# A change to a kernel

A Trainium2 kernel in Tile for eight cores. Each change is traced through the code before it is run; then its result is given, and at the end why.

## The inputs

From the reference program:

~~~python
kernel_name = 'mk_macaron_d1_jaxref_r8_df53ac'
_drawn_inputs = setup_float32
def setup_float32(seed: int=0):
    np.random.seed(seed)
    _w = jnp.asarray
    def _L0_attn_setup():
        import jax, jax.numpy as jnp
        import numpy as np
        B, T, D, H = (64, 64, 128, 128)
        key = jax.random.key(0)
        k1, k2, k3 = jax.random.split(key, 3)
        scale = 0.02
        return {'x': jax.random.normal(k1, (B, T, D), dtype=jnp.float32), 'Wi': jax.random.normal(k2, (H, D), dtype=jnp.float32) * scale, 'bi': jnp.zeros((H,), dtype=jnp.float32), 'Wh': jax.random.normal(k3, (H, H), dtype=jnp.float32) * scale, 'bh': jnp.zeros((H,), dtype=jnp.float32)}
    _L0_attn_in = _L0_attn_setup()
    def _L0_ffn_setup():
        import jax, jax.numpy as jnp
        import numpy as np
        B, T, D, E = (4, 128, 128, 8)
        HD = 4 * D
        key = jax.random.key(0)
        k1, k2, k3, k4 = jax.random.split(key, 4)
        std = 0.5 * D ** (-0.5)
        bound = 3.0 ** 0.5 * std
        x = jax.random.normal(k1, (B, T, D), dtype=jnp.float32)
        router_w = jax.random.normal(k2, (E, D), dtype=jnp.float32) * 0.02
        expert_fc = jax.random.uniform(k3, (E, D, HD), dtype=jnp.float32, minval=-bound, maxval=bound)
        expert_proj = jax.random.normal(k4, (E, D, HD), dtype=jnp.float32) * 0.02
        return {'x': x, 'router_w': router_w, 'expert_fc': expert_fc, 'expert_proj': expert_proj}
    _L0_ffn_in = _L0_ffn_setup()
    _d = {'L0_attn_x': _L0_attn_in['x'], 'L0_attn_Wi': _L0_attn_in['Wi'], 'L0_attn_bi': _L0_attn_in['bi'], 'L0_attn_Wh': _L0_attn_in['Wh'], 'L0_attn_bh': _L0_attn_in['bh'], 'L0_ffn_router_w': _L0_ffn_in['router_w'], 'L0_ffn_expert_fc': _L0_ffn_in['expert_fc'], 'L0_ffn_expert_proj': _L0_ffn_in['expert_proj']}
    _x0 = _d['L0_attn_x']
    _d['L0_attn_x'] = jax.random.normal(jax.random.fold_in(jax.random.key(0), 1), (16, 512, 128), dtype=_x0.dtype)
    del _x0
    return _d
def setup_float32(seed=0):
    import zlib
    import numpy as np
    out = dict(_drawn_inputs(seed))
    spreads = {'L0_attn_bi': (0.0, 0.1), 'L0_attn_bh': (0.0, 0.1)}
    factors = {}
    for name, (base, spread) in spreads.items():
        noise = np.random.default_rng([zlib.crc32(name.encode()), seed]).standard_normal(out[name].shape)
        drawn = base * np.exp(spread * noise) if base else spread * noise
        out[name] = jnp.asarray(drawn.astype(out[name].dtype))
    for name, factor in factors.items():
        out[name] = (out[name] * factor).astype(out[name].dtype)
    return out
def setup_inputs():
    return {k: jnp.asarray(v).astype(jnp.bfloat16) for k, v in setup_float32(0).items()}
~~~

## The kernel

This version passes the check below.

~~~python
import numpy as np
import ml_dtypes
import concourse.bass as bass
import concourse.tile as tile
from concourse import mybir
from concourse.replica_groups import PhysicalAddress, get_dma_mask_from_physical, logical_to_physical_core_id
F32 = mybir.dt.float32
F16 = mybir.dt.float16
BF = mybir.dt.bfloat16
A = mybir.AluOpType
ACT = mybir.ActivationFunctionType
X = mybir.AxisListType.X
ENG = mybir.EngineType
E = 8
CAP = 64
SWEEPS = 4
LIMITS = (0.5, 0.5, 0.6 ** 8, CAP, 2048.5)
LEAD = 2.0
def input_shard_spec():
    return {"L0_attn_x": (("core_a", "core_b", "hbm"), None, None)}
def _consts():
    bf = ml_dtypes.bfloat16
    p = np.arange(128)
    u = []
    u.append(np.eye(128).astype(bf).view(np.uint16))
    u.append((p[:, None] < p[None, :]).astype(bf).view(np.uint16))
    u.append(np.eye(128).astype(np.float16).view(np.uint16))
    u.append(np.tile((np.arange(32) % 8 * 64)[None], (128, 1)).astype(bf).view(np.uint16))
    u.append((np.arange(8)[None] * 64 + p[:, None] % 64).astype(np.float16).view(np.uint16))
    return np.ascontiguousarray(np.concatenate(u, axis=1)).view(bf)
def pe(n, k=1):
    return k * (n * 0.000513 + 0.003)
def act(n, ap=0):
    return 0.05 + n * 0.000834 + 0.093 * ap
def dve(n, speed=1, ptr=0):
    return 0.066 + n / (960.0 * speed) + 0.06 * ptr
URGENCY = {}
WARM = (20.0, 47.0, 0.7)
class Order:
    LAT = {"P": 0.2, "A": 0.14, "V": 0.15, "G": 0.15, "D": 0.0, "Q": 1.5}
    def __init__(self, banks):
        self.ops, self.keys, self.last_w, self.last_r = [], [], {}, {}
        self.banks = banks
        self.users = {}
        self.bank = {}
    def op(self, eng, cost, fn, r=(), w=(), bonus=0.0):
        bonus += URGENCY.get(" ".join(k for k in map(str, w[0] if isinstance(w[0], tuple) else w[:1])), 0.0) if w else 0.0
        alts = eng if isinstance(eng, tuple) else ((eng, cost),)
        i = len(self.ops)
        deps = set()
        for k in r:
            deps.update(self.last_w.get(k, ()))
        for k in w:
            deps.update(self.last_w.get(k, ()))
            deps.update(self.last_r.get(k, ()))
        for k in r:
            self.last_r.setdefault(k, []).append(i)
        for k in w:
            self.last_w[k], self.last_r[k] = [i], []
        tiles = []
        for k in list(r) + list(w):
            if isinstance(k, tuple) and k[0] in self.banks:
                u = k[:2]
                if u not in tiles:
                    tiles.append(u)
                if i not in self.users.setdefault(u, []):
                    self.users[u].append(i)
        deps.discard(i)
        self.ops.append([alts, fn, deps, tiles, bonus])
        self.keys.append((tuple(r), tuple(w)))
        return i
    def run(self):
        n = len(self.ops)
        succ = [[] for _ in range(n)]
        for i, o in enumerate(self.ops):
            for d in o[2]:
                succ[d].append(i)
        cp = [0.0] * n
        for i in range(n - 1, -1, -1):
            alts = self.ops[i][0]
            c = min(a[1] for a in alts)
            lat = self.LAT[alts[0][0]]
            cp[i] = c + max([cp[s] + lat for s in succ[i]], default=0.0)
        prio = [cp[i] + self.ops[i][4] for i in range(n)]
        free = {e: 0.0 for e in "PAVGQ"}
        end, who = [None] * n, [None] * n
        slot_user = {c: [None] * k for c, k in self.banks.items()}
        todo = set(range(n))
        order = []
        wrote, read = [0.0, 0.0], [0.0, 0.0]
        def touches(i, e):
            keys = self.keys[i][1] if e == "P" else self.keys[i][0]
            b = []
            for k in keys:
                if isinstance(k, tuple) and k[0] == "o" and k[1] != -1:
                    b.append(k[3])
                elif isinstance(k, tuple) and (len(k) == 2 and k[0] in ("lg", "pos") or k[0] in ("l1", "l2")):
                    b.append(k[-1])
                elif k in ("sm04", "tot", "most", "sum") or isinstance(k, tuple) and k[0] == "cnt":
                    b.append(0)
            return b
        def slot_for(u, taken=()):
            if u in self.bank:
                return self.bank[u], 0.0
            best = None
            for s, v in enumerate(slot_user[u[0]]):
                if (u[0], s) in taken:
                    continue
                if v is None:
                    t = 0.0
                elif any(end[i] is None for i in self.users[v]):
                    continue
                else:
                    t = max(end[i] for i in self.users[v]) + 0.15
                if best is None or t < best[1]:
                    best = (s, t)
            return best
        touch = [touches(i, o[0][0][0]) for i, o in enumerate(self.ops)]
        while todo:
            cand = []
            for i in todo:
                alts, fn, deps, tiles, _ = self.ops[i]
                if any(end[d] is None for d in deps):
                    continue
                t0, ok, taken = 0.0, True, set()
                for u in tiles:
                    b = slot_for(u, taken)
                    if b is None:
                        ok = False
                        break
                    taken.add((u[0], b[0]))
                    t0 = max(t0, b[1])
                if not ok:
                    continue
                for e, c in alts:
                    if e == "D":
                        cand.append((c, c, i, e, c))
                        continue
                    t = t0
                    for d in deps:
                        lat = 0.0 if (who[d] == e and e in "PA") else 2.0 if e == "Q" else self.LAT[who[d]]
                        t = max(t, end[d] + lat)
                    for b in touch[i]:
                        t = max(t, read[b] + 0.15 if e == "P" else wrote[b] + 0.2)
                    s = max(t, free[e])
                    cand.append((s, s + c, i, e, c))
            assert cand, "no operation can be scheduled"
            best = {}
            for s, f, i, e, c in cand:
                if i not in best or f < best[i][1]:
                    best[i] = (s, f, i, e, c)
            cand = list(best.values())
            m = min(c[0] for c in cand)
            pick = max((c for c in cand if c[0] <= m + 0.05), key=lambda c: prio[c[2]])
            if pick[3] != "D":
                urgent = [c for c in cand if c[3] == pick[3] and c[0] < pick[0] + 0.25 and prio[c[2]] > prio[pick[2]] + 1.0]
                if urgent:
                    pick = max(urgent, key=lambda c: prio[c[2]])
            s, f, i, e, c = pick
            for u in self.ops[i][3]:
                if u not in self.bank:
                    self.bank[u] = slot_for(u)[0]
                    slot_user[u[0]][self.bank[u]] = u
            if e != "D":
                free[e] = f
            end[i], who[i] = f, e
            for b in touch[i]:
                if e == "P":
                    wrote[b] = max(wrote[b], f)
                else:
                    read[b] = max(read[b], f)
            todo.remove(i)
            order.append((s, len(order), i, e))
            self.sched = order
            self.fin = end
        order.sort()
        last, extra = 0.0, []
        for s, k, i, e in order:
            if e == "P":
                if WARM[0] < last < WARM[1]:
                    extra += [(last + 0.067 * (m + 1), -1, None, e) for m in range(int(WARM[2] * (s - last) / 0.067))]
                last = end[i]
        order = sorted(order + extra, key=lambda o: o[:2])
        return [(self.ops[i][1] if i is not None else self.filler, e) for s, _, i, e in order], max(end)
def kernel(tc: tile.TileContext, ins: dict, outs: list) -> None:
    nc = tc.nc
    V, G, S, T = nc.vector, nc.gpsimd, nc.scalar, nc.tensor
    xin = ins["L0_attn_x"].rearrange("b (p j) d -> b p (j d)", j=4)
    Wi, Wh = ins["L0_attn_Wi"], ins["L0_attn_Wh"]
    bi, bh = ins["L0_attn_bi"], ins["L0_attn_bh"]
    rw, fc, pj = ins["L0_ffn_router_w"], ins["L0_ffn_expert_fc"], ins["L0_ffn_expert_proj"]
    out = outs[0]
    ctab = _consts()
    NC = ctab.shape[1]
    cdram = nc.inline_tensor(ctab, name="ctab")
    O = Order({"h": 2, "y": 2, "b": 2, "o": 1})
    slow = []
    bufs = {}
    def op(eng, cost, fn, r=(), w=(), bonus=0.0):
        if slow:
            fn(eng[0][0] if isinstance(eng, tuple) else eng)
        else:
            O.op(eng, cost, fn, r=r, w=w, bonus=bonus)
    with tc.sbuf_pool(name="sb", bufs=1) as sb, tc.psum_pool(name="ps", bufs=1) as ps:
        def buf(shape, dt, name):
            if not slow:
                return sb.tile(shape, dt, name=name)
            key = "s" + name[:-1]
            if key not in bufs:
                bufs[key] = sb.tile(shape, dt, name=key)
            return bufs[key]
        phys = {c: [ps.tile([128, 512], F32, name=f"p{c}{k}") for k in range(2)] for c in "hyb"}
        os_ = ps.tile([128, 1024], F32, name="os")
        def P32(u):
            return phys[u[0]][O.bank.setdefault(u, len(O.bank) % 2)]
        def copy(e, out_, in_):
            if e == "A":
                S.copy(out=out_, in_=in_)
            else:
                V.tensor_copy(out=out_, in_=in_)
        def P16(u):
            return P32(u)[:, 0:256].bitcast(BF)
        def small(b, k):
            o_ = 256 + 512 * b + 32 * k
            return os_[:, o_:o_ + 32]
        chk = os_[:, 416:512]
        xs_ = [buf([128, 4, 128], BF, f"x{b}") for b in range(2)]
        xTs = [buf([128, 512], BF, f"xT{b}") for b in range(2)]
        xtr = ins["L0_attn_x"]
        rwn = buf([128, 8], BF, "rwn")
        cst = buf([128, NC], BF, "cst")
        fcn = [buf([128, 2, 512], BF, f"fcn{q}") for q in range(4)]
        pjT = [buf([128, 4, 4, 128], BF, f"pjT{q}") for q in range(2)]
        WiTn = buf([128, 128], BF, "WiTn")
        WhTn = buf([128, 128], BF, "WhTn")
        bias2 = buf([128, 2], BF, "bias2")
        nc.sync.dma_start_transpose(out=xTs[0][:].unsqueeze(1), in_=xtr[0])
        S.dma_start(out=rwn[:], in_=rw.rearrange("e d -> d e"))
        S.dma_start(out=cst[:], in_=cdram[:])
        S.dma_start(out=xs_[0][:].rearrange("p j d -> p (j d)"), in_=xin[0])
        for q in range(2):
            nc.sync.dma_start(out=fcn[q][:], in_=fc[2 * q:2 * q + 2].rearrange("e d h -> d e h"))
        nc.sync.dma_start_transpose(out=xTs[1][:].unsqueeze(1), in_=xtr[1])
        nc.sync.dma_start(out=xs_[1][:].rearrange("p j d -> p (j d)"), in_=xin[1])
        for q in range(2, 4):
            nc.sync.dma_start(out=fcn[q][:], in_=fc[2 * q:2 * q + 2].rearrange("e d h -> d e h"))
        for q in range(2):
            nc.sync.dma_start_transpose(out=pjT[q][:].rearrange("p c e d -> p c (e d)"),
                                        in_=pj[4 * q:4 * q + 4].rearrange("e d h -> (e d) h"))
        nc.sync.dma_start_transpose(out=WiTn[:].unsqueeze(1), in_=Wi[:, :])
        nc.sync.dma_start_transpose(out=WhTn[:].unsqueeze(1), in_=Wh[:, :])
        nc.sync.dma_start(out=bias2[:, 0:1], in_=bi[:].unsqueeze(1))
        nc.sync.dma_start(out=bias2[:, 1:2], in_=bh[:].unsqueeze(1))
        arrive = {"xT0": 2.7, "rwn": 3.2, "cst": 3.5, "fcn0": 4.3, "x0": 4.7, "fcn1": 5.5, "xT1": 6.0, "x1": 6.3,
                  "fcn2": 7.1, "fcn3": 7.9, "pjT0": 9.7, "pjT1": 11.8, "WiTn": 12.2, "WhTn": 13.4, "bias2": 14.6}
        for k, t in arrive.items():
            op("D", t, lambda e: None, w=[k])
        ident, upper = cst[:, 0:128], cst[:, 128:256]
        identh = cst[:, 256:384].bitcast(F16)
        base = cst[:, 384:416]
        pid8 = cst[:, 416:424].bitcast(F16)
        wz = buf([128, 512], BF, "wz")
        iot = buf([128, 512], F16, "iot")
        code = buf([128, E, 256], F16, "code")
        ones = buf([128, 128], BF, "ones")
        mhalf = buf([128, 4], F32, "mhalf")
        lim = buf([128, 5], F32, "lim")
        bad = buf([128, 3], BF, "bad")
        hit = buf([128, 5], F32, "hit")
        flag = buf([128, 16], F32, "flag")
        flags = buf([16, 8, 16], F32, "flags")
        anyf = buf([16, 1], mybir.dt.int32, "anyf")
        again = [buf([128, 8, 4, 128], BF, f"again{b}") for b in range(2)]
        s1 = buf([128, 128], BF, "s1")
        s2 = buf([128, 128], F32, "s2")
        sq8 = buf([128, 1], F32, "sq8")
        cen = buf([128, 128], BF, "cen")
        H = [[buf([128, 514], BF, f"H{b}{i}") for i in range(3)] for b in range(2)]
        rwc = buf([128, 8], F32, "rwc")
        mean = buf([128, 128], BF, "mean")
        rwT = buf([128, 16], BF, "rwT")
        fcs = buf([128, E, 512], BF, "fcs")
        bias = buf([128, 1], F32, "bias")
        wT = buf([128, 128], BF, "wT")
        WiT, WhT = wT[:], WhTn[:]
        op("V", 0.3, lambda e: V.memset(wz[:], 0.0), w=["wz"], bonus=99)
        op("A", 1.4, lambda e: S.activation(out=wz[:, 0:4], in_=wz[:, 4:8], func=ACT.Tanh), r=["wz"], w=["tables"], bonus=99)
        for k in range(18):
            op("P", 0.22, lambda e: T.matmul(phys["y"][1][:, 0:256], lhsT=wz[:, 8:136], rhs=wz[:, 136:392], start=True, stop=True),
               r=["wz"], w=["warm"], bonus=20)
        def pool_consts(e):
            G.iota(iot[:], pattern=[[1, 512]], base=0, channel_multiplier=0, allow_small_or_imprecise_dtypes=True)
            G.memset(ones[:], 1.0)
            G.memset(mean[:], 1.0 / 128)
            G.memset(mhalf[:], -0.5)
            G.memset(flag[:], 0.0)
            for k, v in enumerate(LIMITS):
                G.memset(lim[:, k:k + 1], v)
            for hb in H[0] + H[1]:
                G.memset(hb[:, 0:2], 0.0)
        op("G", 0.9, pool_consts, w=["iot", "ones", "mean", "mhalf", "hz", "lim"], bonus=99)
        op("G", 1.9, lambda e: G.tensor_copy(out=code[:], in_=pid8.unsqueeze(2).to_broadcast([128, E, 256])),
           r=["cst"], w=["code"])
        op("P", 0.05, lambda e: T.matmul(small(0, 4)[:, 0:8], lhsT=mean[:], rhs=rwn[:], start=True, stop=True),
           r=["mean", "rwn"], w=["sm04"])
        op("V", 0.08, lambda e: V.tensor_tensor(out=rwc[:], in0=rwn[:], in1=small(0, 4)[:, 0:8], op=A.subtract),
           r=["sm04", "rwn"], w=["rwc"])
        op("V", 0.07, lambda e: V.tensor_copy(out=rwT[:, 0:8], in_=rwc[:]), r=["rwc"], w=["rwT"])
        op("V", 0.08, lambda e: V.tensor_tensor(out=rwT[:, 8:16], in0=rwc[:], in1=rwT[:, 0:8], op=A.subtract),
           r=["rwc", "rwT"], w=["rwT"])
        op("V", 0.1, lambda e: V.tensor_scalar(out=cen[:], in0=ident, scalar1=1.0 / 128, scalar2=None, op0=A.subtract),
           r=["cst"], w=["cen"])
        for e_ in range(E):
            u = ("h", f"fc{e_}")
            op("P", pe(512) * 1.5, lambda e, u=u, x=e_: T.matmul(P32(u)[:], lhsT=cen[:], rhs=fcn[x // 2][:, x % 2, :],
                                                                 start=True, stop=True),
               r=["cen", f"fcn{e_ // 2}"], w=[u])
            def ev(e, u=u, x=e_):
                if e == "A":
                    S.copy(out=fcs[:, x, :], in_=P32(u)[:])
                else:
                    V.tensor_copy(out=fcs[:, x, :], in_=P32(u)[:])
            op((("A", act(512)), ("V", dve(512))), 0, ev, r=[u], w=[("fcs", e_)])
        op("V", 0.07, lambda e: V.tensor_tensor(out=bias[:], in0=bias2[:, 0:1], in1=bias2[:, 1:2], op=A.add),
           r=["bias2"], w=["bias"])
        u = ("b", "wT")
        op("P", pe(128), lambda e, u=u: T.matmul(P32(u)[:, 0:128], lhsT=cen[:], rhs=WiTn[:], start=True, stop=True),
           r=["cen", "WiTn"], w=[u])
        op("A", act(128), lambda e, u=u: S.copy(out=wT[:], in_=P32(u)[:, 0:128]), r=[u], w=["wT"])
        u1, u2 = ("b", "n1"), ("b", "n2")
        op("P", pe(128), lambda e: T.matmul(P32(u1)[:, 0:128], lhsT=WhTn[:], rhs=WhTn[:], start=True, stop=True),
           r=["WhTn"], w=[u1], bonus=-30)
        op("A", act(128), lambda e: S.copy(out=s1[:], in_=P32(u1)[:, 0:128]), r=[u1], w=["s1"], bonus=-30)
        op("P", pe(128), lambda e: T.matmul(P32(u2)[:, 0:128], lhsT=s1[:], rhs=s1[:], start=True, stop=True),
           r=["s1"], w=[u2], bonus=-30)
        op("A", act(128) + 0.1, lambda e: S.activation(out=s2[:], in_=P32(u2)[:, 0:128], func=ACT.Square,
                                                       accum_out=sq8[:]), r=[u2], w=["sq8"], bonus=-30)
        op("G", 0.1, lambda e: G.tensor_copy(out=bad[:, 2:3], in_=sq8[:]), r=["sq8"], w=["bad2"], bonus=-30)
        def stats(src, kr, b, n, bon, times):
            st = buf([128, 4, 6], F32, f"st{n}{b}")
            mv = buf([128, 4, 2], F32, f"mv{n}{b}")
            ve = buf([128, 4], F32, f"ve{n}{b}")
            for j in range(4):
                op("V", 0.202, lambda e, j=j: V.bn_stats(out=st[:, j, :], in_=src[:, j, :]), r=[kr(j)], w=[("st", n, b, j)],
                   bonus=bon)
            def ag(e):
                for j in range(4):
                    V.bn_aggr(out=mv[:, j, :], in_=st[:, j, :])
            op("V", 0.35, ag, r=[("st", n, b, j) for j in range(4)], w=[("mv", n, b)], bonus=bon)
            op("V", 0.07, lambda e: V.tensor_scalar(out=ve[:], in0=mv[:, :, 1], scalar1=1e-5, scalar2=times, op0=A.add,
                                                     op1=A.mult),
               r=[("mv", n, b)], w=[("ve", n, b)], bonus=bon)
            return ve, ("ve", n, b)
        def exact_ffn(src, lg, b, n, into=None):
            mx = buf([128, 4], F32, f"mx{b}")
            c8 = buf([128, 8], F32, f"c8{b}")
            oh = buf([128, 4, 8], F32, f"oh{b}")
            r2 = buf([128, 4], F32, f"r2{b}")
            sT = buf([128, 512], BF, f"sT{b}")
            hT = buf([128, 4, 512], BF, f"hT{b}")
            acc = buf([128, 4, 128], F32, f"acc{b}")
            def wide(v):
                return v[:].unsqueeze(2).to_broadcast([128, 4, 8])
            G.iota(c8[:], pattern=[[-1, 8]], base=8, channel_multiplier=0, allow_small_or_imprecise_dtypes=True)
            V.tensor_reduce(out=mx[:], in_=lg, axis=X, op=A.max)
            V.tensor_tensor(out=oh[:], in0=lg, in1=wide(mx), op=A.is_ge)
            V.tensor_tensor(out=oh[:], in0=oh[:], in1=c8[:].unsqueeze(1).to_broadcast([128, 4, 8]), op=A.mult)
            V.tensor_reduce(out=mx[:], in_=oh[:], axis=X, op=A.max)
            V.tensor_tensor(out=oh[:], in0=oh[:], in1=wide(mx), op=A.is_equal)
            ve, _ = stats(src, lambda j: None, b, "x", 0.0, 2.0)
            V.reciprocal(out=r2[:], in_=ve[:])
            V.tensor_tensor(out=oh[:], in0=oh[:], in1=wide(r2), op=A.mult)
            z = ("b", f"sT{b}")
            for j in range(4):
                T.transpose(P16(z)[:, j * 128:(j + 1) * 128], src[:, j, :], ident)
            S.copy(out=sT[:], in_=P16(z))
            V.tensor_copy(out=acc[:], in_=src)
            for x in range(E):
                for c in range(4):
                    u = phys["h"][c % 2]
                    T.matmul(u[:], lhsT=fcs[:, x, c * 128:(c + 1) * 128], rhs=sT[:], start=True, stop=True)
                    S.activation(out=hT[:, c, :], in_=u[:], func=ACT.Relu)
                    V.tensor_tensor(out=hT[:, c, :], in0=hT[:, c, :], in1=hT[:, c, :], op=A.mult)
                u = phys["y"][x % 2]
                for j in range(4):
                    jj = slice(j * 128, (j + 1) * 128)
                    for c in range(4):
                        T.matmul(u[:, jj], lhsT=hT[:, c, jj], rhs=pjT[x // 4][:, c, x % 4, :], start=(c == 0), stop=(c == 3))
                    V.scalar_tensor_tensor(out=acc[:, j, :], in0=u[:, jj], scalar=oh[:, j, x:x + 1], in1=acc[:, j, :],
                                           op0=A.mult, op1=A.add)
            if into is None:
                into = buf([128, 4, 128], BF, f"res{n}{b}")[:]
            V.tensor_copy(out=into, in_=acc[:])
            return into
        def ffn(src, kr, lg, klg, b, n, bon):
            def K(*a):
                return a + (n, b)
            def o_(*a, **k):
                return op(*a, bonus=bon, **k)
            mx = buf([128, 4], F32, f"mx{n}{b}")
            oh = buf([128, 4, 8], BF, f"oh{n}{b}")
            sl = buf([128, 4, 8], F32, f"sl{n}{b}")
            slot = buf([128, 4], F32, f"slot{n}{b}")
            r2 = buf([128, 4], F32, f"r2{n}{b}")
            o_("V", 0.1, lambda e: V.tensor_reduce(out=mx[:], in_=lg, axis=X, op=A.max), r=[klg], w=[K("mx")])
            o_("V", 0.1, lambda e: V.tensor_tensor(out=oh[:], in0=lg, in1=mx[:].unsqueeze(2).to_broadcast([128, 4, 8]),
                                                   op=A.is_ge), r=[klg, K("mx")], w=[K("oh")])
            pos = small(b, 1)
            def rank(e):
                oh2 = oh[:].rearrange("p j e -> p (j e)")
                T.matmul(pos[:, 0:16], lhsT=ident, rhs=base[:, 0:16], start=True, stop=False)
                T.matmul(pos[:, 0:16], lhsT=upper, rhs=oh2[:, 0:16], start=False, stop=True)
                T.matmul(pos[:, 16:32], lhsT=ident, rhs=base[:, 16:32], start=True, stop=False)
                T.matmul(pos[:, 16:32], lhsT=upper, rhs=oh2[:, 16:32], start=False, stop=False)
                T.matmul(pos[:, 16:32], lhsT=ones[:], rhs=oh2[:, 0:16], start=False, stop=True)
            o_("P", 0.12, rank, r=["cst", "ones", K("oh")], w=[("pos", b)])
            cnt = chk[:, 32 * b + 16 * (n == "b"):][:, 0:16]
            def count(e):
                oh2 = oh[:].rearrange("p j e -> p (j e)")
                T.matmul(cnt, lhsT=ones[:], rhs=oh2[:, 0:16], start=True, stop=False)
                T.matmul(cnt, lhsT=ones[:], rhs=oh2[:, 16:32], start=False, stop=True)
            op("P", 0.05, count, r=["ones", K("oh")], w=[("cnt", n, b)], bonus=-30 if n == "a" else bon + 6)
            o_("V", 0.1, lambda e: V.tensor_tensor(out=sl[:], in0=pos.rearrange("p (b e) -> p b e", e=8), in1=oh[:],
                                                   op=A.mult), r=[("pos", b), K("oh")], w=[K("sl")])
            o_("V", 0.1, lambda e: V.tensor_reduce(out=slot[:], in_=sl[:], axis=X, op=A.add), r=[K("sl")], w=[K("slot")])
            ve, kve = stats(src, kr, b, n, bon, 2.0)
            o_("V", 0.09, lambda e: V.reciprocal(out=r2[:], in_=ve[:]), r=[kve], w=[K("r2")])
            yield
            Pm = buf([128, 4, 512], BF, f"P{n}{b}")
            xsT = buf([128, E, 2, CAP], BF, f"xsT{n}{b}")
            for g in range(2):
                u = ("b", f"xs{n}{b}{g}")
                for t in range(2):
                    j = 2 * t + g
                    o_("V", dve(512, 4, 1), lambda e, j=j: V.tensor_scalar(
                        out=Pm[:, j, :], in0=iot[:], scalar1=slot[:, j:j + 1], scalar2=None, op0=A.is_equal),
                        r=["iot", K("slot")], w=[K("P", j)])
                    o_("P", pe(512), lambda e, u=u, j=j, t=t: T.matmul(
                        P32(u)[:], lhsT=src[:, j, :], rhs=Pm[:, j, :], start=(t == 0), stop=(t == 1)),
                        r=[K("P", j), kr(j)], w=[u])
                o_((("A", act(512)), ("V", dve(512))), 0, lambda e, u=u, g=g: copy(
                    e, xsT[:, :, g, :], P32(u)[:].rearrange("p (e s) -> p e s", e=E)), r=[u], w=[K("xsT", g)])
            s16 = buf([128, 4, 64], F16, f"s16{n}{b}")
            o_("G", 0.35, lambda e: G.tensor_copy(
                out=s16[:], in_=slot[:].unsqueeze(2).to_broadcast([128, 4, 64])),
                r=[K("slot")], w=[K("s16")])
            stT = buf([128, 256], F16, f"stT{n}{b}")
            u = ("b", f"sp{n}{b}")
            def spread(e, u=u):
                for t in range(2):
                    T.matmul(P32(u)[:, t * 128:(t + 1) * 128],
                             lhsT=s16[:, 2 * t:2 * t + 2, :].rearrange("p g c -> p (g c)"),
                             rhs=identh, start=True, stop=True)
            o_("P", pe(128, 2), spread, r=[K("s16"), "cst"], w=[u])
            o_("A", act(256), lambda e, u=u: S.copy(out=stT[:], in_=P32(u)[:, 0:256]), r=[u], w=[K("stT")])
            PT = buf([128, E, 256], BF, f"PT{n}{b}")
            for q in range(2):
                eh = slice(q * 4, q * 4 + 4)
                o_("V", dve(1024, 2), lambda e, eh=eh: V.tensor_tensor(
                    out=PT[:, eh, :], in0=stT[:].unsqueeze(1).to_broadcast([128, 4, 256]), in1=code[:, eh, :],
                    op=A.is_equal), r=[K("stT"), "code"], w=[K("PT", q)])
            hS = buf([128, E, 4, 128], BF, f"hS{n}{b}")
            yS = buf([128, E, 128], BF, f"yS{n}{b}")
            for x in range(E):
                u = ("h", f"h{n}{b}{x}")
                yu = ("y", f"y{n}{b}{x // 4}")
                hx = hS[:, x, :, :].rearrange("p c s -> p (c s)")
                def up(e, u=u, x=x):
                    for c in range(4):
                        T.matmul(P32(u)[:, c * 128:(c + 1) * 128], lhsT=fcs[:, x, c * 128:(c + 1) * 128],
                                 rhs=xsT[:, x, :, :].rearrange("p g s -> p (g s)"), start=True, stop=True)
                o_("P", pe(128, 4), up, r=[("fcs", x), K("xsT", 0), K("xsT", 1)], w=[u])
                o_("A", act(512), lambda e, u=u, hx=hx: S.activation(out=hx, in_=P32(u)[:], func=ACT.Relu),
                   r=[u], w=[K("hS", x)])
                def sq(e, hx=hx):
                    (V if e == "V" else G).tensor_tensor(out=hx, in0=hx, in1=hx, op=A.mult)
                o_((("V", dve(512, 2)), ("G", 1.11)), 0, sq, r=[K("hS", x)], w=[K("hS", x)])
                def down(e, yu=yu, x=x):
                    for c in range(4):
                        T.matmul(P32(yu)[:, (x % 4) * 128:(x % 4 + 1) * 128], lhsT=hS[:, x, c, :], rhs=pjT[x // 4][:, c, x % 4, :],
                                 start=(c == 0), stop=(c == 3))
                o_("P", pe(128, 4), down, r=[K("hS", x), f"pjT{x // 4}"], w=[yu + (x,)])
                if x % 4 == 3:
                    o_((("A", act(512)), ("V", dve(512))), 0, lambda e, yu=yu, x=x: copy(
                        e, yS[:, x - 3:x + 1, :], P32(yu)[:].rearrange("p (e d) -> p e d", d=128)),
                        r=[yu + (k,) for k in range(x - 3, x + 1)], w=[K("yS", x // 4)])
            res = buf([128, 4, 128], BF, f"res{n}{b}")
            u = ("o", f"o{n}{b}")
            hu = [("h", f"c{n}{b}{g}") for g in range(2)]
            def sums(t, g):
                if t == 0 or b == 0:
                    return os_[:, g * 512 + t * 128:g * 512 + (t + 1) * 128]
                return P32(hu[g])[:, 0:128]
            for t in range(2):
                def comb(e, t=t):
                    for x in range(E):
                        for g in range(2):
                            gp = slice(g * 64, g * 64 + 64)
                            T.matmul(sums(t, g), lhsT=PT[gp, x, t * 128:(t + 1) * 128],
                                     rhs=yS[gp, x, :], start=(x == 0), stop=(x == E - 1))
                o_("P", 0.62, comb, r=[K("yS", 0), K("yS", 1), K("PT", 0), K("PT", 1)],
                   w=[u + (t, g) for g in range(2)] if t == 0 or b == 0 else hu)
                for g in range(2):
                    j = 2 * t + g
                    o_("V", 0.263, lambda e, j=j, g=g, t=t: V.scalar_tensor_tensor(
                        out=res[:, j, :], in0=sums(t, g),
                        scalar=r2[:, j:j + 1], in1=src[:, j, :], op0=A.mult, op1=A.add),
                        r=[u + (t, g) if t == 0 or b == 0 else hu[g], K("r2"), kr(j)], w=[K("res", j)])
            yield res, lambda j: K("res", j)
        def logits_raw(b, bon):
            lg = small(b, 0)
            def mm(e):
                for j in range(4):
                    for k in range(2):
                        T.matmul(lg[:, j * 8:(j + 1) * 8], lhsT=xTs[b][:, j::4],
                                 rhs=rwT[:, k * 8:k * 8 + 8], start=(k == 0), stop=(k == 1))
            op("P", 0.25, mm, r=[f"xT{b}", "rwT"], w=[("lg", b)], bonus=bon)
            return lg.rearrange("p (j e) -> p j e", e=8), ("lg", b)
        def settled(b, bon, kh, new, old):
            d = buf([128, 512], BF, f"d{b}")
            m = buf([128, 2], F32, f"m{b}")
            op("G", 1.11, lambda e: G.tensor_tensor(out=d[:], in0=new[:, 2:514], in1=old[:, 2:514], op=A.subtract),
               r=kh, w=[("d", b)], bonus=bon)
            op("V", 0.62, lambda e: V.tensor_reduce(out=m[:, 0:1], in_=d[:], axis=X, op=A.max,
                                                   apply_absolute_value=True), r=[("d", b)], w=[("m", b, 0)], bonus=bon)
            op("V", 0.2, lambda e: V.tensor_reduce(out=m[:, 1:2], in_=new[:, 2:130], axis=X, op=A.max,
                                                   apply_absolute_value=True), r=kh, w=[("m", b, 1)], bonus=bon)
            op("V", 0.08, lambda e: V.scalar_tensor_tensor(out=bad[:, b:b + 1], in0=m[:, 1:2], scalar=1.0 / 64,
                                                           in1=m[:, 0:1], op0=A.mult, op1=A.is_lt),
               r=[("m", b, 0), ("m", b, 1)], w=[("bad", b)], bonus=bon)
        def rnn(x1, kr, b, bon):
            def K(*a):
                return a + ("r", b)
            def o_(*a, **k):
                return op(*a, bonus=bon, **k)
            ve, kve = stats(x1, kr, b, "r", bon, 1.0)
            rs = buf([128, 4], F32, f"rs{b}")
            o_("G", 0.85, lambda e: G.tensor_tensor(out=rs[:], in0=ve[:], in1=mhalf[:], op=A.pow), r=[kve, "mhalf"],
               w=[K("rs")])
            u = ("b", f"tp{b}")
            dr = buf([128, 4, 128], BF, f"dr{b}")
            for j in range(4):
                o_("V", 0.163, lambda e, j=j: V.tensor_scalar(out=dr[:, j, :], in0=ident, scalar1=rs[:, j:j + 1],
                                                              scalar2=None, op0=A.mult), r=["cst", K("rs")], w=[K("dr", j)])
                o_("P", pe(128), lambda e, j=j: T.matmul(P32(u)[:, j * 128:(j + 1) * 128], lhsT=x1[:, j, :],
                                                         rhs=dr[:, j, :], start=True, stop=True),
                   r=[K("dr", j), kr(j)], w=[u + (j,)])
            sd = buf([128, 4], F32, f"sd{b}")
            o_("V", 0.08, lambda e: V.tensor_tensor(out=sd[:], in0=ve[:], in1=rs[:], op=A.mult), r=[kve, K("rs")],
               w=[K("sd")])
            xT = buf([128, 512], BF, f"xnT{b}")
            o_("A", act(512), lambda e: S.copy(out=xT[:].rearrange("d (p j) -> d j p", j=4),
                                               in_=P32(u)[:].rearrange("d (j p) -> d j p", j=4)),
               r=[u + (j,) for j in range(4)], w=[K("xT")])
            X0 = H[b][2]
            v = ("b", f"xi{b}")
            o_("P", pe(512), lambda e: T.matmul(P32(v)[:], lhsT=WiT, rhs=xT[:], start=True, stop=True),
               r=["wT", K("xT")], w=[v])
            def add_bias(e):
                if e == "A":
                    S.activation(out=X0[:, 2:514], in_=P32(v)[:], func=ACT.Identity, bias=bias[:])
                else:
                    V.tensor_scalar(out=X0[:, 2:514], in0=P32(v)[:], scalar1=bias[:], scalar2=None, op0=A.add)
            o_((("A", act(512, 1)), ("V", dve(512, 1, 1))), 0, add_bias, r=[v, "bias", "hz"], w=[K("H", 2, 0), K("H", 2, 1)])
            l1 = small(b, 2)
            l2 = small(b, 3)
            def mm1(e):
                for j in range(4):
                    for k in range(2):
                        T.matmul(l1[:, j * 8:(j + 1) * 8], lhsT=xT[:, j::4],
                                 rhs=rwT[:, k * 8:k * 8 + 8], start=(k == 0), stop=(k == 1))
            o_("P", 0.25, mm1, r=[K("xT"), "rwT"], w=[K("l1")])
            l1s = buf([128, 4, 8], F32, f"l1s{b}")
            o_("V", 0.1, lambda e: V.tensor_tensor(out=l1s[:], in0=l1.rearrange("p (j e) -> p j e", e=8),
                                                   in1=sd[:].unsqueeze(2).to_broadcast([128, 4, 8]), op=A.mult),
               r=[K("l1"), K("sd")], w=[K("l1s")])
            if slow:
                cur = 1
                xf = buf([128, 512], F32, f"xf{b}")
                V.tensor_scalar(out=xf[:], in0=P32(v)[:], scalar1=bias[:], scalar2=None, op0=A.add)
                for t in range(512):
                    w_ = phys["y"][t % 2]
                    T.matmul(w_[:, 0:1], lhsT=WhT, rhs=H[b][1][:, t + 1:t + 2], start=True, stop=True)
                    S.activation(out=H[b][1][:, t + 2:t + 3], in_=w_[:, 0:1], func=ACT.Tanh, bias=xf[:, t:t + 1])
            else:
                cur = 2
                for s in range(SWEEPS):
                    nx = s % 2
                    for q in range(2):
                        w_ = ("b", f"hp{b}{s}{q}")
                        def mm2(e, w_=w_, q=q, cur=cur):
                            c0 = q * 256
                            T.matmul(P32(w_)[:, 0:256], lhsT=ident, rhs=X0[:, c0 + 2:c0 + 258], start=True, stop=False)
                            T.matmul(P32(w_)[:, 0:256], lhsT=WhT, rhs=H[b][cur][:, c0 + 1:c0 + 257], start=False, stop=True)
                        o_("P", pe(256, 2), mm2, r=["WhTn", "cst", K("H", 2, q)] + [K("H", cur, k) for k in range(q + 1)], w=[w_])
                        o_("A", act(256), lambda e, w_=w_, q=q, nx=nx: S.activation(
                            out=H[b][nx][:, q * 256 + 2:q * 256 + 258], in_=P32(w_)[:, 0:256], func=ACT.Tanh),
                            r=[w_, "hz"], w=[K("H", nx, q)])
                    cur = nx
            hl = H[b][cur]
            kh = [K("H", cur, 0), K("H", cur, 1)]
            if not slow:
                settled(b, bon + 6, kh + [K("H", 1 - cur, 0), K("H", 1 - cur, 1)], H[b][cur], H[b][1 - cur])
            def mm3(e):
                for j in range(4):
                    for k in range(2):
                        T.matmul(l2[:, j * 8:(j + 1) * 8], lhsT=hl[:, 2 + j:514:4],
                                 rhs=rwT[:, k * 8:k * 8 + 8], start=(k == 0), stop=(k == 1))
            o_("P", 0.25, mm3, r=kh + ["rwT"], w=[K("l2")])
            lg = buf([128, 4, 8], F32, f"lg2{b}")
            o_("V", 0.1, lambda e: V.tensor_tensor(out=lg[:], in0=l2.rearrange("p (j e) -> p j e", e=8), in1=l1s[:],
                                                   op=A.add), r=[K("l2"), K("l1s")], w=[K("lg")])
            z = ("b", f"ht{b}")
            def tr(e):
                for j in range(4):
                    T.transpose(P16(z)[:, j * 128:(j + 1) * 128], hl[:, 2 + j:514:4], ident)
            o_("P", pe(128, 4), tr, r=kh + ["cst"], w=[z])
            x2 = buf([128, 4, 128], BF, f"x2{b}")
            o_("V", dve(512, 2), lambda e: V.tensor_tensor(out=x2[:].rearrange("p j d -> p (j d)"), in0=P16(z),
                                                           in1=x1[:].rearrange("p j d -> p (j d)"), op=A.add),
               r=[z] + [kr(j) for j in range(4)], w=[K("x2")])
            return x2, (lambda j: K("x2")), lg[:], K("lg")
        pieces = [(0, 0, 0, 128), (0, 1, 0, 128), (1, 0, 0, 64), (1, 0, 64, 128), (1, 1, 0, 64), (1, 1, 64, 128)]
        NP = len(pieces)
        every = [buf([128, 8, 2, 128], BF, f"every{k}") for k in range(NP)]
        ov = out.rearrange("(r b) (p t j) d -> b t p r (j d)", r=8, t=2, j=2)
        col = []
        def path(phys, node):
            lg = [logical_to_physical_core_id(k, node) for k in range(128)]
            me = lg.index(phys)
            first = me - me % 8
            masks = [get_dma_mask_from_physical(lg[first + k], lg[first]) for k in range(8)]
            return lg[first], masks[me % 8], sum(bin(v).count("1") for v in masks)
        nodes = 128 if all(path(k, 0) == path(k, 1) for k in range(128)) else 512
        counts = sorted({bin(path(k, 0)[1]).count("1") for k in range(128)})
        def send(ks, yo):
            def f(e):
                cc = col[0]
                for arm in tc.SwitchCoreId([ENG.Pool], n=nodes):
                    rank = arm.logical % 8
                    to, mask, total = path(arm.pa.phys, arm.node_id_4 % 2)
                    pa = PhysicalAddress.from_phys(to)
                    done = cc.sems[NP + 3 + counts.index(bin(mask).count("1"))]
                    for k in ks:
                        b, t, p0, p1 = pieces[k]
                        cc.remote_dma(every[k][p0:p1, rank, :, :], yo[p0:p1, 2 * t:2 * t + 2, :], remote_sem=cc.sems[k],
                                      pid=pa.pnc, routing_id=pa.rid, dma_engine_mask=mask, local_sem=done)
                    cc.wait_inc(done, bin(mask).count("1") * len(ks), acquire_for_writing=[yo[:, 2 * t:2 * t + 2, :]],
                                block_collective=NP - 1 in ks)
                    if rank == 0:
                        for k in ks:
                            cc.wait_inc(cc.sems[k], total, acquire=[every[k][:]])
            return f
        def store(b, t):
            def f(e):
                for k, (b_, t_, p0, p1) in enumerate(pieces):
                    if (b_, t_) == (b, t):
                        nc.sync.dma_start(out=ov[b, t, p0:p1], in_=every[k][p0:p1].rearrange("p r j d -> p r (j d)"))
            return f
        def fallback(cc):
            cc.wait_inc(cc.sems[NP], told[0], acquire=[flags[:]])
            V.tensor_reduce(out=anyf[:], in_=flags[:, :, 0], axis=X, op=A.max)
            rv = nc.values_load(anyf[0:1, 0:1], engines=[ENG.PE, ENG.Activation, ENG.DVE, ENG.Pool], min_val=0, max_val=1,
                                skip_runtime_bounds_check_because="the flag is a comparison's result, 0 or 1")
            slow.append(1)
            with tc.If(rv > 0, preferred_fallthrough_block=False):
                for b in range(2):
                    lg, _ = logits_raw(b, 0.0)
                    x1 = exact_ffn(xs_[b][:], lg, b, "a")
                    x2, _, lg, _ = rnn(x1, lambda j: None, b, 0.0)
                    yo = exact_ffn(x2[:], lg, b, "b")
                    inc = cc.remote_dma_broadcast_einops(again[b][:], yo, remote_sem=cc.sems[NP + 1 + b],
                                                         repeat="R p j d -> S p R j d")
                    cc.wait_inc(cc.sems[NP + 1 + b], inc, acquire=[again[b][:]])
                    for t in range(2):
                        G.dma_start(out=ov[b, t], in_=again[b][:, :, 2 * t:2 * t + 2, :].rearrange("p r j d -> p r (j d)"))
            slow.pop()
        fast, mid = [], []
        for b in range(2):
            bon = LEAD if b == 0 else 0.0
            lg, klg = logits_raw(b, bon)
            x1, k1 = [*ffn(xs_[b], (lambda j, b=b: f"x{b}"), lg, klg, b, "a", bon)][1]
            mid.append(rnn(x1, k1, b, bon))
            fast.append(mid[b][0])
            if b == 0:
                op("D", 20.0, lambda e: None, w=["late"])
                def release(e):
                    for k in range(NP):
                        G.memset(every[k][:], 0.0)
                    G.memset(flags[:], 0.0)
                    for k in range(2):
                        G.memset(again[k][:], 0.0)
                op("G", 0.9, release, r=["late"], w=["every"])
        last = [ffn(*mid[b], b, "b", LEAD if b == 0 else 0.0) for b in range(2)]
        for g in last:
            next(g)
        op("P", 0.03, lambda e: T.matmul(chk[:, 64:67], lhsT=ones[:], rhs=bad[:], start=True, stop=True),
           r=["ones", "bad2", ("bad", 0), ("bad", 1)], w=["tot"], bonus=6)
        kc = [("cnt", n, b) for n in "ab" for b in range(2)]
        op("V", 0.12, lambda e: V.tensor_reduce(out=chk[:, 67:68], in_=chk[:, 0:64], axis=X, op=A.max), r=kc, w=["most"], bonus=6)
        op("V", 0.12, lambda e: V.tensor_reduce(out=chk[:, 68:69], in_=chk[:, 0:64], axis=X, op=A.add), r=kc, w=["sum"], bonus=6)
        op("V", 0.08, lambda e: V.tensor_tensor(out=hit[:], in0=chk[:, 64:69], in1=lim[:], op=A.is_gt),
           r=["tot", "most", "sum", "lim"], w=["hit"], bonus=6)
        op("V", 0.08, lambda e: V.tensor_reduce(out=flag[:, 0:1], in_=hit[:], axis=X, op=A.max), r=["hit"], w=["flag"], bonus=6)
        told = []
        op("G", 0.6, lambda e: told.append(col[0].remote_dma_broadcast_einops(
            flags[:], flag[0:16, :], remote_sem=col[0].sems[NP], repeat="R p f -> S p R f")), r=["flag", "every"], w=["told"])
        outs_ = [next(g) for g in last]
        for b in range(2):
            bon = LEAD if b == 0 else 0.0
            yo, ky = outs_[b]
            for t in range(2):
                op("G", 0.1, send([k for k in range(NP) if pieces[k][:2] == (b, t)], yo), r=[ky(2 * t), ky(2 * t + 1), "every"],
                   w=[("sent", b, t)], bonus=bon)
                op("Q", 1.6, store(b, t), r=[("sent", b, t)], w=[("stored", b, t)], bonus=bon)
        O.filler = lambda e: T.matmul(phys["y"][1][:, 0:128], lhsT=wz[:, 8:136], rhs=wz[:, 136:264], start=True, stop=True)
        order, span = O.run()
        print("MODEL", round(span, 2))
        engines = {ENG.PE, ENG.Activation, ENG.DVE, ENG.Pool}
        at = 1 + [fn for fn, e in order].index(release)
        with tc.manual_schedule(engines=engines):
            for fn, e in order[:at]:
                fn(e)
        with tc.collective(replica_groups=[list(range(8))], shared_outs=[v[:] for v in every + again] + [flags[:]], sems=NP + 3 + len(counts)) as cc:
            col.append(cc)
            with tc.manual_schedule(engines=engines):
                for fn, e in order[at:]:
                    fn(e)
                fallback(cc)
~~~

## The check

Each version is built for the chip and then run in the instruction-level simulator with its race detector on. The run must end, and the outputs must be finite and agree with the reference within bounds. A version can fail by a data race, a semaphore race, a deadlock, NaN or inf, wrong values, a read of memory that it has not written, or a refusal by the build. The simulator fills memory that was never written with NaN and refuses most reads of bytes that still belong to an earlier tile. Tile gives a tile its slot at its first write; tiles of one tag take their slots in the order in which the code first writes them, while other ready work may be reordered; a deadlock over slots is found when the kernel is built.

## Change 1, to the kernel above

~~~diff
--- before.py
+++ after.py
@@ -174,11 +174,17 @@
             self.sched = order
             self.fin = end
         order.sort()
+        busy = []
+        for u, k in self.bank.items():
+            if u[0] == "y" and k == 1:
+                at = [(s, end[i]) for s, _, i, e in order if i in self.users.get(u, ())]
+                busy.append((min(a[0] for a in at) - 0.3, max(a[1] for a in at) + 0.3))
         last, extra = 0.0, []
         for s, k, i, e in order:
             if e == "P":
                 if WARM[0] < last < WARM[1]:
-                    extra += [(last + 0.067 * (m + 1), -1, None, e) for m in range(int(WARM[2] * (s - last) / 0.067))]
+                    extra += [(t, -1, None, e) for t in (last + 0.067 * (m + 1) for m in range(int(WARM[2] * (s - last) / 0.067)))
+                              if not any(a < t < b for a, b in busy)]
                 last = end[i]
         order = sorted(order + extra, key=lambda o: o[:2])
         return [(self.ops[i][1] if i is not None else self.filler, e) for s, _, i, e in order], max(end)
@@ -633,9 +639,11 @@
             return lg[first], masks[me % 8], sum(bin(v).count("1") for v in masks)
         nodes = 128 if all(path(k, 0) == path(k, 1) for k in range(128)) else 512
         counts = sorted({bin(path(k, 0)[1]).count("1") for k in range(128)})
+        sent = []
         def send(ks, yo):
             def f(e):
                 cc = col[0]
+                sent.extend(ks)
                 for arm in tc.SwitchCoreId([ENG.Pool], n=nodes):
                     rank = arm.logical % 8
                     to, mask, total = path(arm.pa.phys, arm.node_id_4 % 2)
@@ -646,7 +654,7 @@
                         cc.remote_dma(every[k][p0:p1, rank, :, :], yo[p0:p1, 2 * t:2 * t + 2, :], remote_sem=cc.sems[k],
                                       pid=pa.pnc, routing_id=pa.rid, dma_engine_mask=mask, local_sem=done)
                     cc.wait_inc(done, bin(mask).count("1") * len(ks), acquire_for_writing=[yo[:, 2 * t:2 * t + 2, :]],
-                                block_collective=NP - 1 in ks)
+                                block_collective=len(sent) == NP)
                     if rank == 0:
                         for k in ks:
                             cc.wait_inc(cc.sems[k], total, acquire=[every[k][:]])
@@ -685,12 +693,13 @@
             if b == 0:
                 op("D", 20.0, lambda e: None, w=["late"])
                 def release(e):
-                    for k in range(NP):
-                        G.memset(every[k][:], 0.0)
                     G.memset(flags[:], 0.0)
                     for k in range(2):
-                        G.memset(again[k][:], 0.0)
-                op("G", 0.9, release, r=["late"], w=["every"])
+                        G.memset(again[k][:, 0, 0, 0:1], 0.0)
+                for k in range(NP):
+                    op("G", 1.2, lambda e, k=k: G.memset(every[k][:].rearrange("p r j d -> p (r j d)").bitcast(F32), 0.0),
+                       w=[("blank", k)], bonus=-40)
+                op("G", 0.2, release, r=["late"] + [("blank", k) for k in range(NP)], w=["every"])
         last = [ffn(*mid[b], b, "b", LEAD if b == 0 else 0.0) for b in range(2)]
         for g in last:
             next(g)
~~~

### Trace

1. The diff, hunk by hunk.
   - `Order.run`: builds `busy`, the time windows of tiles on slot 1 of `y`, and drops fillers inside them. It touches PSUM `phys["y"][1]`.
   - `send`: a list `sent` is made and extended by `ks` at emission.
   - `block_collective` becomes `len(sent) == NP`. Semaphore indices do not change.
   - `release`: the six `every[k]` memsets become separate "G" ops through an F32 view. `again[k]` is memset on one column only, and `flags` stays whole.

2. Are the `busy` names sound? `self.bank` maps `u` such as `("y","yb00")` to 0 or 1. `self.users` is keyed by `k[:2]`, and `down` writes `yu + (x,)`, whose first two items are that same `u`. The list `at` therefore holds four `down` ops and one copy, and is never empty for a placed tile. `order` at that point holds 4-tuples with a real `i`, because the fillers are added later. The inner generator reads `last`, and the list is built before `last = end[i]`. The variables `a, b, t` are local to the comprehensions. The hunk runs.

3. What do the remaining fillers write? `O.filler` is a matmul with `start=True` into `phys["y"][1][:, 0:128]`, columns used by expert `x % 4 == 0`. A filler emitted between `down` of x=0 and the copy would overwrite those columns. With a window of, say, (30.0, 36.0), candidates 29.967, 30.034 and 30.101 keep only the first. The window starts 0.3 before the first `down` and ends 0.3 after the copy's modelled end, so in the emitted list every filler stands before the first `down` or after the copy. Tile orders same-tile accesses by that list. The hunk can only remove a clobber.

4. Could a filler split an accumulation group? `down` emits its four matmuls inside one `fn`, so nothing is placed between them. The two-op `xs` groups (`start=(t == 0)`) are in `b` banks, which no filler touches. By the Trainium skill's PSUM page, `start` clears bits only in the bank it writes, so other banks are safe.

5. `sent` by hand. The pieces per (b, t) are [0], [1], [2,3] and [4,5]. Each `f` is called once, from `for fn, e in order[at:]`. In the order 00, 01, 10, 11 the length goes 1, 2, 4, 6, so only the fourth gives True. In the order 00, 10, 01, 11 it goes 1, 3, 4, 6. `sent.extend(ks)` stands before the `SwitchCoreId` loop, so all arms of one send get the same value. Exactly one send blocks, and it is the last emitted. The old condition named piece 5, whatever its place.

6. Do the semaphore counts move? `wait_inc(done, popcount * len(ks))` and `wait_inc(cc.sems[k], total)` are as before. `cc.sems` has `NP + 3 + len(counts)` entries, and the indices NP, NP+1+b and NP+3+i are all unaltered.

7. The `blank` ops. Each writes `("blank", k)`; the key's head is not in `self.banks`, so no slot is asked for. `touches` takes a G op's read keys, which are empty. The `URGENCY` lookup joins strings and returns 0. `e, k=k` binds the loop value, and `fn(e)` passes one argument. Inside `run`, `self.ops[i][0]` is `(("G", 1.2),)`, which is legal.

8. Is the memset view legal? `every[k]` is [128, 8, 2, 128] bf16, 2048 contiguous elements or 4096 bytes per partition. It merges to `p (r j d)` and reads as 1024 float32. A whole SBUF tile should start at a multiple of 4: tiles are padded to 32 bytes. GpSimd writes SBUF here, not PSUM. Zero has the same bytes in both types, so a later bf16 read sees 0.0. The printed code elsewhere bitcasts to an equal or narrower type; widening of an even last dimension is the one form without a precedent here.

9. Are all `every` tiles written before they are shared or read? `release` reads every `("blank", k)`, so its start is after all six. `order` sorts by start, and `at` is one past `release`, so all six memsets stand in the first `manual_schedule`, before `tc.collective`. No remote write of another core can be met by a late local memset, unless the entry to the collective does not order it; that entry covers `shared_outs` just as it did for the old memsets. `told` and each `send` read the key "every", written by `release`, so they come after `col.append(cc)`.

10. What of non-zero ranks? `store` runs on every core and reads `every[k][p0:p1]`. Ranks 1 to 7 have no remote arrival there, so the bytes come from the memset, which still covers all 128 partitions and all columns. On rank 0 `acquire=[every[k][:]]` precedes the store.

11. `again[k][:, 0, 0, 0:1]` writes 2 bytes of 8192 per partition. Is the rest read unwritten? The only reader is the `G.dma_start` in `fallback`, after `remote_dma_broadcast_einops(again[b][:], ...)` and its `wait_inc(..., acquire=[again[b][:]])`. The broadcast's shape `S p R j d` fills all eight ranks. The branch is also guarded by `rv > 0`. The first write gives the tile its slot, and with `bufs=1` and its own name there is no earlier tile in it. `shared_outs` declares a destination; no printed line reads through it.

12. Does the new G work risk a cycle? The blanks have no inputs and sit in a start-sorted list, so each engine's order agrees with the dependencies. At 1.2 each they fill gaps after `pool_consts` (0.9) up to about 8.1, before "late" at 20.0. They may delay the `code` copy and shift later placements, but `run` recomputes slots, and Tile derives waits from the actual accesses. A memset reads nothing, so Q7 cores running apart see no stale bytes.

13. Does a shifted schedule upset bank `os`? `sums` uses columns 0:256 of each bank, `small` 256:416 of bank 0 and 256:384 of bank 1, and `chk` 416:512 of bank 0. Each accumulating group there is emitted inside one `fn`, so a `start` elsewhere never cuts one.

14. Weighing. No certain fault appears. The riskiest new access is the nearly unwritten `again` in `shared_outs`, closed by the broadcast and `acquire=[again[b][:]]` before its only read. The widening bitcast is a smaller build risk. The forecast is that the version passes.

Verdict before the run: it passes the check (chance of passing: 86 in 100).

### Result

The version passed the check.

## Why change 1 passed

A near version read memory that it had not written, or went out of bounds:

~~~text
concourse.bass_interp.WorkerFailure: Worker process crashed during simulation: 2 (exit code 1), 3 (exit code 1), 4 (exit code 1), 5 (exit code 1), 7 (exit code 1)
Worker 2 raised RuntimeError: Attempt to read data for sbuf tensor every1_168 (id: 51) accessed memory that's partially uninitialized
(The other workers' errors are in this exception's `raised`, and on stderr.)
~~~

From that version to this one (the hunks that bear on the fault; one other is left out):

~~~diff
--- before.py
+++ after.py
@@ -732,10 +694,11 @@
                 op("D", 20.0, lambda e: None, w=["late"])
                 def release(e):
-                    for k in range(NP):
-                        G.memset(every[k][:, 0, 0, 0:1], 0.0)
                     G.memset(flags[:], 0.0)
                     for k in range(2):
                         G.memset(again[k][:, 0, 0, 0:1], 0.0)
-                op("G", 0.9, release, r=["late"], w=["every"])
+                for k in range(NP):
+                    op("G", 1.2, lambda e, k=k: G.memset(every[k][:].rearrange("p r j d -> p (r j d)").bitcast(F32), 0.0),
+                       w=[("blank", k)], bonus=-40)
+                op("G", 0.2, release, r=["late"] + [("blank", k) for k in range(NP)], w=["every"])
         last = [ffn(*mid[b], b, "b", LEAD if b == 0 else 0.0) for b in range(2)]
         for g in last:
~~~

The place that could most easily have broken is the clearing of `every` on the cores that receive nothing. In `send`, each core's address `to` is that of the group's first core, so `remote_dma` writes only rank 0's `every`. Yet `store` runs on every core and its `nc.sync.dma_start` reads all of `every[k][p0:p1]`. Outside rank 0 only the local memset can have written those bytes.

The change narrows the memset of `again` to one column but keeps a whole one for `every`: `G.memset(every[k][:].rearrange("p r j d -> p (r j d)").bitcast(F32), 0.0)`. It covers 1024 float32, 4096 bytes, on each of 128 partitions. `release` reads all six `("blank", k)` keys, which places them before the collective opens.

The near version had `G.memset(every[k][:, 0, 0, 0:1], 0.0)`, one bf16 per partition. Its message names `every1_168` as "partially uninitialized" on worker 2, with workers 3, 4, 5 and 7 crashed as well; the only printed reader of `every` is `store`'s DMA.

The deciding rule comes from the message: the bytes that a DMA such as `store`'s reads from a tile must have been written in that tile before the read. `again` survives one column because its only printed reader is in the fallback, after a broadcast that pushes all eight slices and `acquire=[again[b][:]]`.

On a chip. No chip run of this version is shown, and a pass in the simulator leaves that open.

The trace in hindsight. The forecast was right. Steps 9 and 10 decided it: six full memsets before the collective, and `store` on ranks 1 to 7 reading only those bytes.

Step 12 is false in one number: "up to about 8.1" leaves out the `code` copy on the same engine. That copy becomes ready at 3.5 and outranks the blanks, so the last blank ends in the model at 0.9 + 1.9 + 7.2 = 10.0 at the earliest; `release` reads all six `("blank", k)` keys and so waits for it in any case.

The pass settles for the build and simulator the open doubts of step 8, the widening bitcast, and step 11, the nearly unwritten `again` in `shared_outs`. Step 9's entry ordering of the collective rested on what Tile does there, which is not printed.

To carry over. When a clearing memset of a receive buffer is narrowed or moved, check each core that receives nothing: if it still stores the whole buffer and nothing else there writes it, the memset must cover every byte that the store reads.
